# Node features moved from a resident SBUF array to DRAM, with one pair loaded at a time for the transform in both layers

A Trainium2 kernel in raw Bass, reviewed for correctness before it was run.

## The reference

~~~python
import numpy as np
import jax
import jax.numpy as jnp
def _softmax(x, axis=-1):
    return jax.nn.softmax(x, axis=axis)
def _gelu(x):
    return jax.nn.gelu(x, approximate=True)
def _silu(x):
    return jax.nn.silu(x)
def _sigmoid(x):
    return jax.nn.sigmoid(x)
def _layernorm(x, axis=-1, eps=1e-05):
    m = jnp.mean(x, axis=axis, keepdims=True)
    v = jnp.var(x, axis=axis, keepdims=True)
    return (x - m) / jnp.sqrt(v + eps)
def _scatter_add(tgt, idx, src, axis=0):
    return tgt.at[idx].add(src)
def _segment_sum(src, seg, n):
    return jax.ops.segment_sum(src, seg, n)
kernel_name = 'mk_gnn_ffn_d1_gnn_r8_d13a0a'
def setup_inputs(seed: int=0):
    np.random.seed(seed)
    _w = jnp.asarray
    def _rec_inputs():
        import jax
        import jax.numpy as jnp
        _gk = jax.random.key(seed)
        x = -8.776e-05 + 1 * jax.random.normal(jax.random.fold_in(_gk, 1), (6250, 256), jnp.float32)
        _s = jax.random.randint(jax.random.fold_in(_gk, 2), (100000,), 0, 6250, jnp.int32)
        _d = jax.random.randint(jax.random.fold_in(_gk, 3), (100000,), 0, 6250, jnp.int32)
        _loop = jnp.arange(6250, dtype=jnp.int32)
        src = jnp.concatenate([_s, _d, _loop])
        dst = jnp.concatenate([_d, _s, _loop])
        _o = jnp.argsort(dst, stable=True)
        src = src[_o]
        dst = dst[_o]
        edge_type_8 = jax.random.randint(jax.random.fold_in(_gk, 12), (206250,), 0, 8, jnp.int32)
        node_type_5 = jax.random.randint(jax.random.fold_in(_gk, 13), (6250,), 0, 5, jnp.int32)
        return (x, src, dst, edge_type_8, node_type_5)
    x, src, dst, edge_type_8, node_type_5 = _rec_inputs()
    def _L0_gnn_setup():
        import jax, jax.numpy as jnp
        import numpy as np
        N = 2500
        E = 80000
        R = 8
        B = 4
        T = 5
        D = 256
        def _rgcn_conv(x, edge_index, edge_type, basis, comp, root, bias):
            n = x.shape[0]
            W = jnp.einsum('rb,bde->rde', comp, basis)
            h = jnp.einsum('nd,rde->nre', x, W)
            src, dst = (edge_index[0], edge_index[1])
            msg = h[src, edge_type]
            seg = dst * R + edge_type
            sums = jax.ops.segment_sum(msg, seg, num_segments=n * R)
            cnt = jax.ops.segment_sum(jnp.ones((msg.shape[0],), msg.dtype), seg, num_segments=n * R)
            mean = sums / jnp.maximum(cnt, 1.0)[:, None]
            agg = mean.reshape(n, R, -1).sum(axis=1)
            return agg + x @ root + bias
        key = jax.random.key(seed)
        ks = jax.random.split(key, 16)
        s = 0.05
        inp = {'x': jax.random.normal(ks[0], (N, D), jnp.float32), 'edge_index': jax.random.randint(ks[1], (2, E), 0, N), 'node_type': jax.random.randint(ks[2], (N,), 0, T), 'edge_type': jax.random.randint(ks[3], (E,), 0, R), 'basis0': jax.random.normal(ks[4], (B, D, D), jnp.float32) * s, 'comp0': jax.random.normal(ks[5], (R, B), jnp.float32) * s, 'root0': jax.random.normal(ks[6], (D, D), jnp.float32) * s, 'bias0': jnp.zeros((D,), jnp.float32), 'basis1': jax.random.normal(ks[7], (B, D, D), jnp.float32) * s, 'comp1': jax.random.normal(ks[8], (R, B), jnp.float32) * s, 'root1': jax.random.normal(ks[9], (D, D), jnp.float32) * s, 'bias1': jnp.zeros((D,), jnp.float32), 'lin_w': jax.random.normal(ks[10], (T, D, D), jnp.float32) * s, 'lin_b': jnp.zeros((T, D), jnp.float32)}
        return inp
    _L0_gnn_all = _L0_gnn_setup()
    _L0_gnn_in = {k: v for k, v in _L0_gnn_all.items() if k in ('basis0', 'comp0', 'root0', 'bias0', 'basis1', 'comp1', 'root1', 'bias1', 'lin_w', 'lin_b')}
    del _L0_gnn_all
    def _L0_ffn_setup():
        import jax, jax.numpy as jnp
        import numpy as np
        E = 8
        K = 2
        D = 256
        H = 512
        DOUT = 256
        EPS = 1e-05
        key = jax.random.key(seed)
        ks = jax.random.split(key, 9)
        s = 0.02
        return {'x': jax.random.normal(ks[0], (4, 1024, D), jnp.float32), 'gamma': 1.0 + 0.05 * jax.random.normal(ks[1], (D,), jnp.float32), 'beta': 0.05 * jax.random.normal(ks[2], (D,), jnp.float32), 'Wr': 0.01 * jax.random.normal(ks[3], (D, E), jnp.float32), 'br': jnp.zeros((E,), jnp.float32), 'W1': s * jax.random.normal(ks[4], (E, D, H), jnp.float32), 'b1': s * jax.random.normal(ks[5], (E, H), jnp.float32), 'W2': s * jax.random.normal(ks[6], (E, H, DOUT), jnp.float32), 'b2': s * jax.random.normal(ks[7], (E, DOUT), jnp.float32)}
    _L0_ffn_all = _L0_ffn_setup()
    _L0_ffn_in = {k: v for k, v in _L0_ffn_all.items() if k in ('gamma', 'beta', 'Wr', 'br', 'W1', 'b1', 'W2', 'b2')}
    del _L0_ffn_all
    return {'x': x, 'src': src, 'dst': dst, 'edge_type_8': edge_type_8, 'node_type_5': node_type_5, 'L0_gnn_basis0': _L0_gnn_in['basis0'], 'L0_gnn_comp0': _L0_gnn_in['comp0'], 'L0_gnn_root0': _L0_gnn_in['root0'], 'L0_gnn_bias0': _L0_gnn_in['bias0'], 'L0_gnn_basis1': _L0_gnn_in['basis1'], 'L0_gnn_comp1': _L0_gnn_in['comp1'], 'L0_gnn_root1': _L0_gnn_in['root1'], 'L0_gnn_bias1': _L0_gnn_in['bias1'], 'L0_gnn_lin_w': _L0_gnn_in['lin_w'], 'L0_gnn_lin_b': _L0_gnn_in['lin_b'], 'L0_ffn_gamma': _L0_ffn_in['gamma'], 'L0_ffn_beta': _L0_ffn_in['beta'], 'L0_ffn_Wr': _L0_ffn_in['Wr'], 'L0_ffn_br': _L0_ffn_in['br'], 'L0_ffn_W1': _L0_ffn_in['W1'], 'L0_ffn_b1': _L0_ffn_in['b1'], 'L0_ffn_W2': _L0_ffn_in['W2'], 'L0_ffn_b2': _L0_ffn_in['b2']}
def reference(x, src, dst, edge_type_8, node_type_5, L0_gnn_basis0, L0_gnn_comp0, L0_gnn_root0, L0_gnn_bias0, L0_gnn_basis1, L0_gnn_comp1, L0_gnn_root1, L0_gnn_bias1, L0_gnn_lin_w, L0_gnn_lin_b, L0_ffn_gamma, L0_ffn_beta, L0_ffn_Wr, L0_ffn_br, L0_ffn_W1, L0_ffn_b1, L0_ffn_W2, L0_ffn_b2):
    import jax
    import jax.numpy as jnp
    def _L0_gnn_ref(x, edge_index, node_type, edge_type, basis0, comp0, root0, bias0, basis1, comp1, root1, bias1, lin_w, lin_b):
        import jax, jax.numpy as jnp
        import numpy as np
        N = 2500
        E = 80000
        R = 8
        B = 4
        T = 5
        D = 256
        def _rgcn_conv(x, edge_index, edge_type, basis, comp, root, bias):
            n = x.shape[0]
            W = jnp.einsum('rb,bde->rde', comp, basis)
            h = jnp.einsum('nd,rde->nre', x, W)
            src, dst = (edge_index[0], edge_index[1])
            msg = h[src, edge_type]
            seg = dst * R + edge_type
            sums = jax.ops.segment_sum(msg, seg, num_segments=n * R)
            cnt = jax.ops.segment_sum(jnp.ones((msg.shape[0],), msg.dtype), seg, num_segments=n * R)
            mean = sums / jnp.maximum(cnt, 1.0)[:, None]
            agg = mean.reshape(n, R, -1).sum(axis=1)
            return agg + x @ root + bias
        h = jax.nn.relu(_rgcn_conv(x, edge_index, edge_type, basis0, comp0, root0, bias0))
        h = jax.nn.relu(_rgcn_conv(h, edge_index, edge_type, basis1, comp1, root1, bias1))
        ht = jnp.einsum('nd,tde->nte', h, lin_w)
        out = jnp.take_along_axis(ht, node_type[:, None, None], axis=1)[:, 0, :]
        return out + lin_b[node_type]
    def _L0_ffn_ref(x, gamma, beta, Wr, br, W1, b1, W2, b2):
        import jax, jax.numpy as jnp
        import numpy as np
        E = 8
        K = 2
        D = 256
        H = 512
        DOUT = 256
        EPS = 1e-05
        mu = jnp.mean(x, axis=-1, keepdims=True)
        var = jnp.mean(jnp.square(x - mu), axis=-1, keepdims=True)
        xn = (x - mu) * jax.lax.rsqrt(var + EPS) * gamma + beta
        logits = jnp.einsum('bsd,de->bse', xn, Wr) + br
        top_vals, top_idx = jax.lax.top_k(logits, K)
        w = jax.nn.softmax(top_vals, axis=-1)
        w_full = jnp.einsum('bsk,bske->bse', w, jax.nn.one_hot(top_idx, E, dtype=w.dtype))
        y = jnp.zeros(x.shape[:-1] + (DOUT,), x.dtype)
        for e in range(E):
            h = jax.nn.gelu(jnp.einsum('bsd,dh->bsh', xn, W1[e]) + b1[e], approximate=False)
            y_e = jnp.einsum('bsh,hd->bsd', h, W2[e]) + b2[e]
            y = y + y_e * w_full[..., e, None]
        return y
    edge_index = jnp.stack([src, dst])
    x = x + _L0_gnn_ref(_layernorm(x, axis=-1), edge_index, node_type_5, edge_type_8, L0_gnn_basis0, L0_gnn_comp0, L0_gnn_root0, L0_gnn_bias0, L0_gnn_basis1, L0_gnn_comp1, L0_gnn_root1, L0_gnn_bias1, L0_gnn_lin_w, L0_gnn_lin_b)
    x = x + _L0_ffn_ref(_layernorm(x, axis=-1)[None], L0_ffn_gamma, L0_ffn_beta, L0_ffn_Wr, L0_ffn_br, L0_ffn_W1, L0_ffn_b1, L0_ffn_W2, L0_ffn_b2)[0]
    return x
_drawn_inputs = setup_inputs
def setup_inputs(seed=0):
    import zlib
    import numpy as np
    out = dict(_drawn_inputs(seed))
    spreads = {'L0_gnn_bias0': (0.0, 0.1),
     'L0_gnn_bias1': (0.0, 0.1),
     'L0_gnn_lin_b': (0.0, 0.1),
     'L0_ffn_br': (0.0, 0.1)}
    factors = {'L0_ffn_gamma': 6.276, 'L0_ffn_beta': 5.211, 'L0_ffn_b1': 8.0, 'L0_ffn_b2': 4.403}
    for name, (base, spread) in spreads.items():
        noise = np.random.default_rng([zlib.crc32(name.encode()), seed]).standard_normal(out[name].shape)
        drawn = base * np.exp(spread * noise) if base else spread * noise
        out[name] = jnp.asarray(drawn.astype(out[name].dtype))
    for name, factor in factors.items():
        out[name] = (out[name] * factor).astype(out[name].dtype)
    return out
~~~

## The kernel before

This version passed the check below.

Parts that the change does not touch are left out, as marked.

~~~python
from contextlib import ExitStack
import math
import concourse.bass as bass
from concourse import mybir
ALU = mybir.AluOpType
ACT = mybir.ActivationFunctionType
AX = mybir.AxisListType
F32 = mybir.dt.float32
BF16 = mybir.dt.bfloat16
I32 = mybir.dt.int32
U32 = mybir.dt.uint32
P = 128
N, D, E, R, NBASIS, TYPES = 6250, 256, 206250, 8, 4, 5
EXPERTS, HID = 8, 512
EPS = 1e-5
HALVES = D // P
HCH = HID // P
BD = 64
SLOTS = BD * R
BLOCKS = -(-N // BD)
PAIRS = -(-N // P)
NPAD = PAIRS * P
LAST = N - (PAIRS - 1) * P
MEAN = E / N
START = 1
RUN = 3
TILES = 18
CAP = TILES * P
EROWS, ECOLS = 125, E // 125
EWINDOWS = E // CAP + 2
PADLEN, PADROWS = EWINDOWS * CAP - E, 6
PADKEY = float(BLOCKS * SLOTS)
GROUP = 7
GROUPS = PAIRS // GROUP
PARTS = 3
MROWS = (BLOCKS + 1) * SLOTS
SPARE = BLOCKS * SLOTS + P
MIXES = R * NBASIS
STEPS = -(-E // P)
QUADS = SLOTS // P
MCOLS = D + 1
# ... lines 42 to 49 left out
WIN = tile_windows()
HOT_AT = [R * sum(hi - lo for lo, hi in WIN[:k]) for k in range(TILES + 1)]
HOT_MAX = R * max(hi - lo for lo, hi in WIN)
# ... lines 53 to 61 left out
def build(nc, x, src, dst, etype, ntype, basis0, comp0, root0, bias0, basis1, comp1, root1, bias1,
          lin_w, lin_b, gamma, beta, Wr, br, W1, b1, W2, b2, out):
    with ExitStack() as ctx:
        def sb(name, shape, dt):
            return ctx.enter_context(nc.sbuf_tensor(name, shape, dt))
        def sem(name):
            return ctx.enter_context(nc.semaphore(name))
        def dram(name, shape, dt):
            return nc.dram_tensor(name, shape, dt, kind="Internal").ap()
        key_d = dram("key_d", (EWINDOWS * CAP,), F32)
        src_d = dram("src_d", (EWINDOWS * CAP,), F32)
        table = [dram("table0", (NPAD, PARTS * D), BF16), dram("table1", (NPAD, PARTS * D), BF16)]
        idx_d = dram("idx_d", (P, BLOCKS, TILES), I32)
        rel_d = dram("rel_d", (P, BLOCKS, TILES), F32)
        inv_d = dram("inv_d", (BLOCKS, SLOTS), F32)
        sums_d = dram("sums_d", (MROWS, MCOLS), F32)
        featT = sb("featT", [P, HALVES, NPAD], F32)
        slot = sb("slot", [P, TILES, PARTS * D], BF16)
        basis_sb = sb("basis_sb", [P, NBASIS, HALVES, D], F32)
        mixed = sb("mixed", [P, NBASIS, HALVES, P], F32)
        scaled = sb("scaled", [P, HALVES, R, P], F32)
        ffn_w = sb("ffn_w", [P, HALVES * EXPERTS * HID + EXPERTS * HCH * D], F32)
        w1_sb = ffn_w[:, 0:HALVES * EXPERTS * HID].rearrange("p (e k h) -> p e k h", e=EXPERTS, k=HALVES)
        w2_sb = ffn_w[:, HALVES * EXPERTS * HID:].rearrange("p (e c d) -> p e c d", e=EXPERTS, c=HCH)
        linw_sb = sb("linw_sb", [P, TYPES, HALVES, D], F32)
        root_sb = sb("root_sb", [P, HALVES, D], F32)
        wr_sb = sb("wr_sb", [P, HALVES, EXPERTS], F32)
        small = sb("small", [P, 96], F32)
        bias_sb = [small[:, 0:2], small[:, 2:4]]
# ... lines 91 to 105 left out
        inv = sb("inv", [P, 2, SLOTS], F32)
        hcur = sb("hcur", [P, HALVES, P], F32)
        parts = sb("parts", [P, PARTS, D], BF16)
        rest = sb("rest", [P, D], F32)
# ... lines 110 to 117 left out
        mv = sb("mv", [P, 2], F32)
        rstd = sb("rstd", [P, 1], F32)
        idle = sb("idle", [P, 1], F32)
        std = sb("std", [P, 1], F32)
        xnT = sb("xnT", [P, HALVES, P], F32)
        lg = sb("lg", [P, EXPERTS], F32)
        top = sb("top", [P, 8], F32)
        topi = sb("topi", [P, 8], U32)
        topf = sb("topf", [P, 2], F32)
        soft = sb("soft", [P, 4], F32)
        wfull = sb("wfull", [P, 2, EXPERTS], F32)
        wfT = sb("wfT", [EXPERTS, P], F32)
        act = sb("act", [P, 2, HCH, P], F32)
        o = sb("o", [P, D], F32)
        def carve(t, at, n):
            return t[:, at:at + n]
        GW = GROUP * D
        xg = [carve(ffn_w, i * GW, GW).rearrange("p (t d) -> p t d", t=GROUP) for i in range(2)]
        xn = [carve(ffn_w, (2 + i) * GW, GW).rearrange("p (t d) -> p t d", t=GROUP) for i in range(2)]
        grest = carve(ffn_w, 4 * GW, GW).rearrange("p (t d) -> p t d", t=GROUP)
        gparts = [carve(ffn_w, 5 * GW + i * PARTS * GW // 2, PARTS * GW // 2).bitcast(BF16).rearrange(
            "p (t q d) -> p t q d", t=GROUP, q=PARTS) for i in range(2)]
        gvar = sb("gvar", [P, GROUP], F32)
        eps_col = sb("eps_col", [P, 1], F32)
        gstats = sb("gstats", [P, GROUP, 6], F32)
        gmv = sb("gmv", [P, GROUP, 2], F32)
        grstd = sb("grstd", [P, 2, GROUP], F32)
        gshift = sb("gshift", [P, 2, GROUP], F32)
        early = slot[:, :, :].rearrange("p t d -> p (t d)").bitcast(F32)
        raw = early[0:EROWS, 0:3 * ECOLS].bitcast(I32).rearrange("p (a c) -> p a c", a=3)
        win = early[0:BLOCKS, 0:2 * CAP].rearrange("p (a c) -> p a c", a=2)
        late = scaled[:, :, :, :].rearrange("p a r n -> p (a r n)")
        edge_f = [late[0:EROWS, 0:ECOLS],
                  basis_sb[:, :, :, :].rearrange("p b k d -> p (b k d)")[0:EROWS, 0:ECOLS]]
        rows = linw_sb[:, :, :, :].rearrange("p t k d -> p (t k d)")[0:BLOCKS, 0:ECOLS]
        idx_all = carve(ffn_w, 5 * GW + PARTS * GW, BLOCKS * TILES).bitcast(I32).rearrange(
            "p (b t) -> p b t", t=TILES)
        rel_all = hot[:, :, :].rearrange("p a c -> p (a c)").bitcast(F32)[:, 0:BLOCKS * TILES].rearrange(
            "p (b t) -> p b t", t=TILES)
        padt = [inv[0:PADROWS, :, :].rearrange("p a c -> p (a c)")[:, 0:PADLEN // PADROWS],
                act[0:PADROWS, :, :, :].rearrange("p a c n -> p (a c n)")[:, 0:PADLEN // PADROWS]]
        limit_col = sb("limit_col", [P, 1], F32)
        limit_row = x1[:, 0:BLOCKS]
# ... lines 161 to 165 left out
        MW = QUADS * MCOLS
# ... lines 167 to 183 left out
        bank = [ctx.enter_context(nc.psum_tensor(f"bank{i}", [P, 512], F32)) for i in range(8)]
        S = bank[0:2]
        T, T2, C = bank[2], bank[3], bank[4]
        HP = bank[4:6]
        YP = bank[6:8]
# ... lines 189 to 225 left out
        g_T = sem("g_T")
        g_Tc = sem("g_Tc")
        g_out = [sem(f"g_out{i}") for i in range(2)]
        idx_in = [sem(f"idx_in{i}") for i in range(2)]
        gathered = [sem(f"gathered{k}") for k in range(TILES)]
        used = {k: sem(f"used{k}") for k in range(RUN - 1, TILES, RUN)}
        hot_ready = sem("hot_ready")
        sc_ready = sem("sc_ready")
        tr_done = sem("tr_done")
        relu_done = sem("relu_done")
        hT_done = sem("hT_done")
        feat_saved = sem("feat_saved")
        hi_done = sem("hi_done")
        rest_done = sem("rest_done")
        mid_done = sem("mid_done")
        lo_done = sem("lo_done")
        parts_out = sem("parts_out")
        inv_out = sem("inv_out")
        inv_in = [sem(f"inv_in{i}") for i in range(2)]
        node_in = sem("node_in")
        mask_done = sem("mask_done")
        lin_ps = sem("lin_ps")
        lin_acc = sem("lin_acc")
        zn_done = sem("zn_done")
        znT_done = sem("znT_done")
# ... lines 251 to 263 left out
        N_WEIGHTS = 12
# ... lines 265 to 281 left out
        def summed(eng, G, h, back=0):
            eng.wait_ge(used[TILES - 1], G * 2 + (START + h + 1 - back))
        def is_general(eng):
            eng.wait_ge(general_known, 1)
            return eng.value_load(general_i[0:1, 0:1], min_val=0, max_val=1)
        block = ctx.enter_context(nc.Block())
        x_g = x[0:(GROUPS - 1) * GROUP * P, :].rearrange("(g t p) d -> g p t d", t=GROUP, p=P)
        tab_g = table[0].rearrange("(g t p) d -> g p t d", t=GROUP, p=P)
        tab_p = table[1].rearrange("(g p) d -> g p d", p=P)
        inv_p = inv_d.rearrange("(g a) s -> g a s", a=2)
        @block.sync
        def _(sp):
# ... lines 294 to 297 left out
            def load_group(i, g):
                if not isinstance(g, int) or g >= 2:
                    sp.wait_ge(g_norm, g - 1)
                if isinstance(g, int) and g == GROUPS - 1:
                    base = g * GROUP * P
                    sp.dma_start(xg[i][:, 0:GROUP - 1, :], x[base:base + (GROUP - 1) * P, :].rearrange(
                        "(t p) d -> p t d", p=P)).then_inc(xg_in[i], 16)
                    sp.dma_start(xg[i][0:LAST, GROUP - 1, :], x[N - LAST:N, :]).then_inc(xg_in[i], 16)
                else:
                    src_ap = x_g[g] if isinstance(g, int) else x_g[bass.ds(g, 1), :, :, :].rearrange(
# ... lines 308 to 355 left out
            def load_edges(h, G, p):
# ... lines 357 to 359 left out
                with sp.If(general):
                    sp.dma_start(sums_sb[h], sums_d[bass.ds(b * SLOTS, SLOTS), :].rearrange(
                        "(q p) c -> p q c", p=P)).then_inc(sums_in[h], 16)
                with sp.Else():
                    load_tables(h, b)
            def general_sums(layer):
                sp.wait_ge(zeros_made, layer + 1)
                with sp.Fori(layer * (BLOCKS + 1), (layer + 1) * (BLOCKS + 1)) as b:
                    at = b - layer * (BLOCKS + 1)
                    sp.dma_start(sums_d[bass.ds(at * SLOTS, SLOTS), :].rearrange("(p q) c -> p (q c)", p=P),
                                 zeros).then_inc(sums_cleared, 16)
                    sp.wait_ge(sums_cleared, b * 16 + 16)
                    plain()
                with sp.Fori(0, STEPS) as i:
                    for v, a in ((g_key, key_d), (g_srcf, src_d)):
                        sp.dma_start(v, a[bass.ds(i * P, P)].rearrange("(p a) -> p a", a=1)).then_inc(edge_in, 16)
                    sp.wait_ge(added, i * 16 + (layer * STEPS * 16 + 16))
                    plain()
            def load_tables(h, b):
                cut = bass.ds(b, 1)
                sp.dma_start(idx[:, h, :], idx_d[:, cut, :].rearrange("p a t -> p (a t)")).then_inc(idx_in[h], 16)
                sp.dma_start(rel[:, h, :], rel_d[:, cut, :].rearrange("p a t -> p (a t)")).then_inc(idx_in[h], 16)
            def store_inv(p):
                sp.wait_ge(sc_ready, p * 2 + 2)
                sp.dma_start(inv_p[bass.ds(p, 1), :, :], inv[0:1, :, :]).then_inc(inv_out, 16)
            with sp.If(general):
                for i in range(2):
# ... lines 387 to 389 left out
                load_edges(h, 0, 0)
            for i in range(2):
                sp.wait_ge(g_out[i], 16 * (4 - i))
            sp.wait_ge(g_Tc, GROUPS)
            sp.dma_start(linw_sb[:, :, :, :].rearrange("p t k d -> p (t k) d"),
                         lin_w.rearrange("t (k p) d -> p (t k) d", p=P)).then_inc(ffn_in, 16)
            def load_expert(e):
                at = bass.ds(e, 1)
                sp.dma_start(w1_sb[:, at, :, :].rearrange("p e k h -> p (e k) h"),
                             W1[at, :, :].rearrange("e (k p) h -> p (e k) h", p=P)).then_inc(ffn_in, 16)
                sp.dma_start(w2_sb[:, at, :, :].rearrange("p e c d -> p (e c) d"),
                             W2[at, :, :].rearrange("e (c p) d -> p (e c) d", p=P)).then_inc(ffn_in, 16)
            def first_layer(p):
                for h in range(2):
                    load_edges(h, p, p)
                store_inv(p - 1)
            with sp.Fori(1, EXPERTS + 1) as p:
                first_layer(p)
                load_expert(p - 1)
            with sp.Fori(EXPERTS + 1, PAIRS) as p:
                first_layer(p)
            store_inv(PAIRS - 1)
            sp.wait_ge(tr_done, PAIRS)
            sp.dma_start(root_sb[:, :, :], root1.rearrange("(k p) e -> p k e", p=P)).then_inc(basis_in[1], 16)
            sp.dma_start(basis_sb[:, :, :, :].rearrange("p b k e -> p (b k) e"),
                         basis1.rearrange("b (k p) e -> p (b k) e", p=P)).then_inc(basis_in[1], 16)
            sp.wait_ge(inv_out, 16 * PAIRS)
            def load_inv(h, G, p):
                sp.wait_ge(sc_ready, (G * 2 + h) - 1)
                sp.dma_start(inv[:, h, :], inv_p[bass.ds(p, 1), h, :].rearrange(
                    "a s -> (a s)").partition_broadcast(P)).then_inc(inv_in[h], 16)
            def load_nodes(p, n=P):
                sp.wait_ge(lin_acc, START + 6 * p)
                at = bass.ds(p * P, n)
                sp.dma_start(xcur[0:n, :], x[at, :]).then_inc(node_in, 16)
                sp.dma_start(ntcol[0:n, :], ntype[at].rearrange("(p a) -> p a", a=1)).then_inc(node_in, 16)
                sp.dma_start(ntrow[:, 0:n], ntype[at].partition_broadcast(TYPES)).then_inc(node_in, 16)
            with sp.If(general):
                sp.wait_ge(parts_out, 16 * PAIRS)
                general_sums(1)
            for h in range(2):
                load_edges(h, PAIRS, 0)
                load_inv(h, PAIRS, 0)
            with sp.Fori(1, PAIRS) as p:
                for h in range(2):
                    load_edges(h, p + PAIRS, p)
                    load_inv(h, p + PAIRS, p)
                load_nodes(p - 1)
            load_nodes(PAIRS - 1, LAST)
            sp.wait_ge(out_done, 16 * PAIRS)
        @block.gpsimd
        def _(gp):
            def plain():
                gp.sem_inc(pool_waited, 1)
            gp.memset(padt[0], PADKEY)
            gp.memset(padt[1], 0.0).then_inc(s_const, 1)
            gp.memset(ones_f[:, :], 1.0)
            gp.memset(ones_b[:, :], 1.0)
            gp.memset(eps_col[:, :], EPS)
            gp.iota(limit_col[:, :], [[0, 1]], base=0, channel_multiplier=SLOTS,
                    allow_small_or_imprecise_dtypes=True)
# ... lines 451 to 463 left out
            gp.indirect_dma_start(out=rows, out_offset=None, in_=key_d[0:E].rearrange("(p c) -> p c", c=ECOLS),
                                  in_offset=bass.IndirectOffsetOnAxis(ap=row_i[0:BLOCKS, 0:1], axis=0)).then_inc(rows_in, 16)
            gp.wait_ge(start_ready, 1)
            for i, a in enumerate((key_d, src_d)):
                gp.indirect_dma_start(out=win[:, i, :], out_offset=None,
                                      in_=a.rearrange("(p c) -> p c", c=CAP),
                                      in_offset=bass.IndirectOffsetOnAxis(ap=start_i[0:BLOCKS, 0:1], axis=1)).then_inc(win_in, 16)
            def gather(layer, h, k):
                gp.indirect_dma_start(out=slot[:, k, :], out_offset=None, in_=table[layer],
                                      in_offset=bass.IndirectOffsetOnAxis(ap=idx[:, h, k:k + 1], axis=0)).then_inc(gathered[k], 16)
            def gathers(layer, G):
                blocks = [gp.snap(G * 2 + (START + h)) for h in range(2)]
                for h in range(2):
                    n = blocks[h]
                    gp.wait_ge(idx_in[h], G * 32 + 32)
                    for k in range(TILES):
# ... lines 480 to 482 left out
                        if k < TILES - 1:
                            gather(layer, h, k)
                    with gp.If(gp.value_load(last_tile[0:1, bass.ds((G - layer * PAIRS) * 2 + h, 1)], min_val=0,
                                             max_val=1)):
                        gather(layer, h, TILES - 1)
            def general_sums(layer):
# ... lines 489 to 495 left out
                with gp.Fori(0, STEPS) as i:
# ... lines 497 to 499 left out
                    gp.indirect_dma_start(out=g_rows, out_offset=None, in_=table[layer],
                                          in_offset=bass.IndirectOffsetOnAxis(ap=g_src, axis=0)).then_inc(edge_rows, 16)
                    gp.wait_ge(dest_ready, n + 1)
                    plain()
                    gp.wait_ge(edge_sum_out, n + 1)
                    plain()
                    gp.indirect_dma_start(out=sums_d, out_offset=bass.IndirectOffsetOnAxis(ap=g_dest, axis=0),
                                          in_=g_sum, in_offset=None, compute_op=ALU.add).then_inc(added, 16)
                    gp.wait_ge(added, n * 16 + 16)
# ... lines 509 to 523 left out
        def _(act_):
            sc = nc.scalar
            def norm_group(i, g):
                act_.wait_ge(g_var, g + 1)
                sc.activation(gvar[:, :], gvar[:, :], ACT.Sqrt, bias=eps_col[:, :]).then_inc(g_std, 1)
                act_.wait_ge(g_stat, g + 1)
                if not isinstance(g, int) or g >= 2:
                    act_.wait_ge(g_Tc, g - 1)
                    act_.wait_ge(g_rest, g - 1)
                for t in range(GROUP):
                    last = sc.activation(xn[i][:, t, :], xg[i][:, t, :], ACT.Identity,
                                         bias=gshift[:, i, t:t + 1], scale=grstd[:, i, t:t + 1])
                last.then_inc(g_norm, 1)
                act_.wait_ge(g_norm, g + 1)
                if not isinstance(g, int) or g >= 2:
                    act_.wait_ge(g_out[i], 8 * (g - i))
                sc.activation(gparts[i][:, :, 0, :], xn[i], ACT.Copy).then_inc(g_hi, 1)
                for j in range(4):
                    n = min(4, 2 * GROUP - 4 * j) // 2
                    act_.wait_ge(g_T, g * 4 + j + 1)
                    node = g * (GROUP * P) + j * 2 * P
                    for k in range(HALVES):
                        last = sc.activation(featT[:, k, bass.ds(node, n * P)],
                                             bank[j][:, k * n * P:(k + 1) * n * P], ACT.Copy)
                last.then_inc(g_Tc, 1)
            norm_group(0, 0)
            norm_group(1, 1)
            with act_.Fori(1, (GROUPS - 1) // 2) as g2:
                for i in range(2):
                    norm_group(i, g2 * 2 + i)
            norm_group(0, GROUPS - 1)
            act_.wait_ge(weights_in, 16 * N_WEIGHTS)
            def relu(layer, G, p):
                act_.wait_ge(tr_done, G + 1)
                if layer == 0:
                    act_.wait_ge(hT_done, p)
                    act_.wait_ge(feat_saved, p)
                for k in range(HALVES):
                    last = sc.activation(hcur[:, k, :], T[:, k * P:(k + 1) * P], ACT.Relu,
                                         bias=bias_sb[layer][:, k:k + 1])
                last.then_inc(relu_done, 1)
            def publish(p):
                act_.wait_ge(hT_done, p + 1)
                act_.wait_ge(parts_out, p * 16)
                sc.activation(parts[:, 0, :], T2[:, 0:D], ACT.Copy).then_inc(hi_done, 1)
                act_.wait_ge(rest_done, START + p + 1)
                sc.activation(parts[:, 1, :], rest[:, :], ACT.Copy).then_inc(mid_done, 1)
                act_.wait_ge(lo_done, START + p + 1)
                act_.wait_ge(mid_done, START + p + 1)
                act_.dma_start(tab_p[bass.ds(p, 1), :, :].rearrange("a p d -> (a p) d"),
                               parts[:, :, :].rearrange("p q d -> p (q d)")).then_inc(parts_out, 16)
            relu(0, 0, 0)
            publish(0)
            with act_.Fori(1, PAIRS) as p:
                relu(0, p, p)
                publish(p)
            def dense(p, n=P):
                act_.wait_ge(out_done, p * 16)
                relu(1, p + PAIRS, p)
                for i in range(2):
                    act_.wait_ge(ln_var, p * 2 + i + 1)
                    sc.activation(std[:, :], mv[:, 1:2], ACT.Sqrt, bias=eps_col[:, :]).then_inc(ln_std, 1)
                act_.wait_ge(znT_done, START + p + 1)
                for k in range(HALVES):
                    last = sc.activation(xnT[:, k, :], T2[:, k * P:(k + 1) * P], ACT.Identity,
                                         bias=beta_sb[:, k:k + 1], scale=gamma_sb[:, k:k + 1])
                last.then_inc(xnT_done, 1)
                for e in range(EXPERTS):
                    act_.wait_ge(h_ps, p * EXPERTS + e + 1)
                    if e >= 2:
                        act_.wait_ge(y_ps, p * EXPERTS + e - 1)
                    for c in range(HCH):
                        last = sc.activation(act[:, e % 2, c, :], HP[e % 2][:, c * P:(c + 1) * P], ACT.Gelu,
                                             bias=b1_sb[:, e * HCH + c:e * HCH + c + 1])
                    last.then_inc(h_act, 1)
                    if e == 0:
                        act_.wait_ge(margin_done, p + 1)
                        sc.activation(soft[:, 1:2], soft[:, 0:1], ACT.Tanh, scale=0.5).then_inc(tanh_done, 1)
                    if e == 3:
                        act_.wait_ge(wfT_ps, p + 1)
                        sc.activation(wfT[:, :], T2[0:EXPERTS, 256:256 + P], ACT.Copy).then_inc(wfT_done, 1)
                act_.wait_ge(y_acc, (p + 1) * EXPERTS)
                act_.dma_start(out[bass.ds(p * P, n), :], o[0:n, :]).then_inc(out_done, 16)
            dense(0)
            with act_.Fori(1, PAIRS - 1) as p:
# ... lines 609 to 612 left out
        def _(dve):
# ... lines 614 to 628 left out
            B = slice(0, BLOCKS)
# ... lines 630 to 637 left out
            def group_stats(i, g):
                dve.wait_ge(xg_in[i], 8 * (g - i) + 16 + (16 if isinstance(g, int) and g == GROUPS - 1 else 0))
                if not isinstance(g, int) or g >= 1:
                    dve.wait_ge(g_norm, g)
# ... lines 642 to 664 left out
            GL = 3
# ... lines 666 to 731 left out
            def mix_bases(layer, G, nodes, first=0, last_=MIXES):
                if first == 0:
                    if not isinstance(G, int) or G > 0:
                        dve.wait_ge(tr_done, G)
                    dve.wait_ge(sc_ready, G * 2 + nodes.stop // BD)
                for j in range(first, last_):
# ... lines 738 to 761 left out
            def scale(layer, h, G, p):
# ... lines 763 to 767 left out
                    ch.link(v.reciprocal(iv, iv))
                else:
                    dve.wait_ge(inv_in[h], p * 16 + 16)
                if h == 0:
                    dve.wait_ge(mixed_ready, G)
                for k in range(HALVES):
                    last = v.tensor_tensor(
                        scaled[:, k, :, h * BD:(h + 1) * BD].rearrange("p r n -> p n r"),
                        S[k][:, :].rearrange("p (n r) -> p n r", r=R),
                        iv.rearrange("p (n r) -> p n r", r=R), ALU.mult)
                last.then_inc(sc_ready, 1)
            def save(p):
                dve.wait_ge(relu_done, START + p + 1)
                v.tensor_copy(featT[:, :, bass.ds(p * P, P)], hcur[:, :, :]).then_inc(feat_saved, 1)
                dve.wait_ge(hi_done, p + 1)
                dve.wait_ge(mid_done, START + p)
                dve.wait_ge(lo_done, START + p)
                v.tensor_tensor(rest[:, :], T2[:, 0:D], parts[:, 0, :], ALU.subtract).then_inc(rest_done, 1)
                dve.wait_ge(mid_done, START + p + 1)
                v.tensor_tensor(parts[:, 2, :], rest[:, :], parts[:, 1, :], ALU.subtract).then_inc(lo_done, 1)
            def layer_norm(dst_, src_, count):
                plain()
                ch.link(v.bn_stats(stats[:, :], src_))
                plain()
                v.bn_aggr(mv[:, :], stats[:, :]).then_inc(ln_var, 1)
                dve.wait_ge(ln_std, count)
# ... lines 794 to 801 left out
            def typed(p):
                if not isinstance(p, int) or p > 0:
                    dve.wait_ge(y_acc, p * EXPERTS)
                for j in range(TYPES + 1):
# ... lines 806 to 808 left out
                    v.scalar_tensor_tensor(out=x1[:, :], in0=YP[j % 2][:, 0:D], scalar=s, in1=acc[:, :],
                                           op0=ALU.mult, op1=ALU.add).then_inc(lin_acc, 1)
                    dve.wait_ge(lin_acc, START + p * 6 + j + 1)
                dve.wait_ge(znT_done, START + p)
                ch.link(layer_norm(zn[:, :], x1[:, :], p * 2 + 1))
                layer_norm(zn[:, :], zn[:, :], p * 2 + 2).then_inc(zn_done, 1)
# ... lines 815 to 832 left out
            def mix(p, between=lambda e: None):
                for e in range(EXPERTS):
# ... lines 835 to 840 left out
                    if e == 5:
                        dve.wait_ge(b2_ps, p + 1)
                        v.tensor_tensor(o[:, :], o[:, :], T[:, 0:D], ALU.add).then_inc(b2_added, 1)
                        dve.wait_ge(b2_added, START + p + 1)
                    between(e)
            def layer_steps(layer):
# ... lines 847 to 854 left out
                def body(p, more=True):
                    G = p + g0
# ... lines 857 to 910 left out
        def _(pe):
# ... lines 912 to 916 left out
            def turn_group(i, g):
                pe.wait_ge(g_norm, g + 1)
                pe.wait_ge(g_Tc, g)
                for j in range(4):
                    n = min(4, 2 * GROUP - 4 * j) // 2
# ... lines 922 to 968 left out
            def aggregate(layer, h, G, late=()):
                pe.wait_ge(sc_ready, G * 2 + h)
                with pe.If(general):
                    pe.wait_ge(sums_in[h], G * 16 + 16)
                    for q in range(QUADS):
                        at = slice(q * P, (q + 1) * P)
                        if layer == 0:
                            t.matmul(C[:, at], sums_sb[h][:, q, D:MCOLS].broadcast_to([P, P]), ident[:, :],
                                     start=True, stop=True)
                        for f in range(HALVES):
                            last = t.transpose(S[f][:, at], sums_sb[h][:, q, f * P:(f + 1) * P], ident[:, :])
                    last.then_inc(used[TILES - 1], 1)
# ... lines 981 to 984 left out
            def aggregate_fast(layer, h, G, late):
                pe.wait_ge(hot_ready, G * 2 + h + 1)
                full = pe.snap(G * 32 + (h * 16 + 16)) if not isinstance(G, int) else G * 32 + h * 16 + 16
                at = ((G - layer * PAIRS) * 2 + h)
                at = slice(at, at + 1) if isinstance(at, int) else bass.ds(at, 1)
                last_full = pe.value_load(last_count[0:1, layer, at], min_val=16, max_val=32 * BLOCKS)
                for k in range(TILES):
# ... lines 992 to 997 left out
                    if layer == 0:
                        t.matmul(C[:, R * lo:R * hi], ones_b[:, :], oh, start=(k == 0), stop=(k == TILES - 1),
                                 skip_group_check=True)
                    for f in range(HALVES):
                        for q in range(PARTS):
                            last = t.matmul(S[f][:, R * lo:R * hi],
                                            slot[:, k, q * D + f * P:q * D + (f + 1) * P], oh,
                                            start=(k == 0 and q == 0), stop=(k == TILES - 1 and q == PARTS - 1),
                                            skip_group_check=True)
                    if k % RUN == RUN - 1:
                        last.then_inc(used[k], 1)
            def transform(layer, G, p):
                pe.wait_ge(mixed_ready, G + 1)
                if layer == 0:
                    pe.wait_ge(relu_done, START + p)
                else:
                    pe.wait_ge(b2_added, START + p)
                for o_ in range(HALVES):
                    n = 0
                    for k in range(HALVES):
                        t.matmul(T[:, o_ * P:(o_ + 1) * P], root_sb[:, k, o_ * P:(o_ + 1) * P],
                                 featT[:, k, bass.ds(p * P, P)], start=(k == 0), stop=False)
                        for b in range(NBASIS):
                            n += 1
                            last = t.matmul(T[:, o_ * P:(o_ + 1) * P], basis_sb[:, b, k, o_ * P:(o_ + 1) * P],
                                            mixed[:, b, k, :], start=False, stop=(n == NBASIS * HALVES))
                last.then_inc(tr_done, 1)
            def turn(p):
                pe.wait_ge(relu_done, START + p + 1)
                pe.wait_ge(rest_done, START + p)
                for k in range(HALVES):
                    last = t.transpose(T2[:, k * P:(k + 1) * P], hcur[:, k, :], ident[:, :])
                last.then_inc(hT_done, 1)
            def typed(p):
                pe.wait_ge(relu_done, START + p + (PAIRS + 1))
                pe.wait_ge(mask_done, p + 1)
                for j in range(TYPES + 1):
                    if j >= 2:
                        pe.wait_ge(lin_acc, START + p * 6 + (j - 1))
                    Y = YP[j % 2][:, 0:D]
                    if j < TYPES:
                        t.matmul(Y, hcur[:, 0, :], linw_sb[:, j, 0, :], start=True, stop=False)
                        last = t.matmul(Y, hcur[:, 1, :], linw_sb[:, j, 1, :], start=False, stop=True)
                    else:
                        last = t.matmul(Y, tmaskT[:, :], linb_sb[:, :], start=True, stop=True)
                    last.then_inc(lin_ps, 1)
            def turn_normed(p):
                pe.wait_ge(zn_done, p + 1)
                for k in range(HALVES):
                    last = t.transpose(T2[:, k * P:(k + 1) * P], zn[:, k * P:(k + 1) * P], ident[:, :])
                last.then_inc(znT_done, 1)
            def experts(p, between=lambda: None):
                pe.wait_ge(xnT_done, p + 1)
                for k in range(HALVES):
                    t.matmul(T[:, 0:EXPERTS], xnT[:, k, :], wr_sb[:, k, :], start=(k == 0), stop=False)
                t.matmul(T[:, 0:EXPERTS], ones_f[0:1, :], br_sb[:, :], start=False, stop=True).then_inc(lg_done, 1)
                def up(e):
                    if e >= 2:
                        pe.wait_ge(h_act, p * EXPERTS + (e - 1))
                    for c in range(HCH):
                        for k in range(HALVES):
                            last = t.matmul(HP[e % 2][:, c * P:(c + 1) * P], w1_sb[:, e, k, c * P:(c + 1) * P],
                                            xnT[:, k, :], start=(k == 0), stop=(k == HALVES - 1))
                    last.then_inc(h_ps, 1)
                def down(e):
# ... lines 1063 to 1065 left out
                    else:
                        pe.wait_ge(lin_acc, START + p * 6 + 6)
                    for c in range(HCH):
                        last = t.matmul(YP[e % 2][:, 0:D], act[:, e % 2, c, :], w2_sb[:, e, c, :],
                                        start=(c == 0), stop=(c == HCH - 1))
                    last.then_inc(y_ps, 1)
                up(0)
                up(1)
                for e in range(EXPERTS):
# ... lines 1075 to 1082 left out
                    if e == 4:
                        pe.wait_ge(wfT_done, p + 1)
                        t.matmul(T[:, 0:D], wfT[:, :], b2_sb[:, :], start=True, stop=True).then_inc(b2_ps, 1)
            pe.wait_ge(g_Tc, GROUPS)
            pe.wait_ge(weights_in, 16 * N_WEIGHTS)
            with pe.If(general):
# ... lines 1089 to 1093 left out
                aggregate(0, 0, p)
                transform(0, p - 1, p - 1)
                aggregate(0, 1, p)
                turn(p - 1)
            transform(0, PAIRS - 1, PAIRS - 1)
            turn(PAIRS - 1)
            with pe.If(general):
                general_sums(1)
            aggregate(1, 0, PAIRS)
            aggregate(1, 1, PAIRS)
            pe.wait_ge(basis_in[1], 32)
            pe.wait_ge(ffn_in, 16 * (2 * EXPERTS + 1))
            pe.wait_ge(feat_saved, PAIRS)
            with pe.Fori(1, PAIRS) as p:
                transform(1, p + (PAIRS - 1), p - 1)
                aggregate(1, 0, p + PAIRS, ((RUN, lambda: typed(p - 1)), (TILES - RUN, lambda: turn_normed(p - 1))))
                experts(p - 1, lambda: aggregate(1, 1, p + PAIRS))
            transform(1, 2 * PAIRS - 1, PAIRS - 1)
            typed(PAIRS - 1)
            turn_normed(PAIRS - 1)
            experts(PAIRS - 1)
_INS = ['x', 'src', 'dst', 'edge_type_8', 'node_type_5', 'L0_gnn_basis0', 'L0_gnn_comp0', 'L0_gnn_root0',
        'L0_gnn_bias0', 'L0_gnn_basis1', 'L0_gnn_comp1', 'L0_gnn_root1', 'L0_gnn_bias1', 'L0_gnn_lin_w',
        'L0_gnn_lin_b', 'L0_ffn_gamma', 'L0_ffn_beta', 'L0_ffn_Wr', 'L0_ffn_br', 'L0_ffn_W1', 'L0_ffn_b1',
        'L0_ffn_W2', 'L0_ffn_b2']
def kernel(**inputs):
# ... lines 1120 to 1122 left out
    from concourse.bass_utils import run_bass_kernel_spmd as _run
    nc = _bacc.Bacc("TRN2", target_bir_lowering=False, num_devices=1)
    arrays, args = {}, []
    for name in _INS:
        a = _np.ascontiguousarray(inputs[name])
        arrays[f"in_{name}_dram"] = a
        args.append(nc.dram_tensor(f"in_{name}_dram", a.shape, _mybir.dt.from_np(a.dtype), kind="ExternalInput").ap())
    args.append(nc.dram_tensor("out_0_dram", (N, D), _mybir.dt.float32, kind="ExternalOutput").ap())
# ... lines 1131 to 1134 left out
~~~

## The change

The transposed node features no longer stay in SBUF for the whole kernel. The norm stage stages each group in a carved buffer and stores it to `feat_d[0]`, and the first layer stores its relu output straight from `hcur` to `feat_d[1]`. SP then loads one pair of 128 nodes into `feat` before each root matmul. This frees about 48 KiB per partition, part of which is set aside as an enlarged activation buffer.

~~~diff
--- before.py
+++ after.py
@@ -70,13 +70,14 @@
             return nc.dram_tensor(name, shape, dt, kind="Internal").ap()
         key_d = dram("key_d", (EWINDOWS * CAP,), F32)
         src_d = dram("src_d", (EWINDOWS * CAP,), F32)
         table = [dram("table0", (NPAD, PARTS * D), BF16), dram("table1", (NPAD, PARTS * D), BF16)]
+        feat_d = [dram(f"feat{i}_d", (PAIRS, P, HALVES * P), F32) for i in range(2)]
         idx_d = dram("idx_d", (P, BLOCKS, TILES), I32)
         rel_d = dram("rel_d", (P, BLOCKS, TILES), F32)
         inv_d = dram("inv_d", (BLOCKS, SLOTS), F32)
         sums_d = dram("sums_d", (MROWS, MCOLS), F32)
-        featT = sb("featT", [P, HALVES, NPAD], F32)
+        feat = sb("feat", [P, HALVES, P], F32)
         slot = sb("slot", [P, TILES, PARTS * D], BF16)
         basis_sb = sb("basis_sb", [P, NBASIS, HALVES, D], F32)
         mixed = sb("mixed", [P, NBASIS, HALVES, P], F32)
         scaled = sb("scaled", [P, HALVES, R, P], F32)
@@ -126,9 +127,11 @@
         topf = sb("topf", [P, 2], F32)
         soft = sb("soft", [P, 4], F32)
         wfull = sb("wfull", [P, 2, EXPERTS], F32)
         wfT = sb("wfT", [EXPERTS, P], F32)
-        act = sb("act", [P, 2, HCH, P], F32)
+        act_mem = sb("act_mem", [P, 3 * 2 * HCH * P], F32)
+        act, act_hi, act_lo = [act_mem[:, i * 2 * HCH * P:(i + 1) * 2 * HCH * P].rearrange(
+            "p (a c n) -> p a c n", a=2, c=HCH) for i in range(3)]
         o = sb("o", [P, D], F32)
         def carve(t, at, n):
             return t[:, at:at + n]
         GW = GROUP * D
@@ -136,8 +139,9 @@
         xn = [carve(ffn_w, (2 + i) * GW, GW).rearrange("p (t d) -> p t d", t=GROUP) for i in range(2)]
         grest = carve(ffn_w, 4 * GW, GW).rearrange("p (t d) -> p t d", t=GROUP)
         gparts = [carve(ffn_w, 5 * GW + i * PARTS * GW // 2, PARTS * GW // 2).bitcast(BF16).rearrange(
             "p (t q d) -> p t q d", t=GROUP, q=PARTS) for i in range(2)]
+        gfeat = act_mem[:, 2 * HCH * P:2 * HCH * P + GW].rearrange("p (t k n) -> p t k n", t=GROUP, k=HALVES)
         gvar = sb("gvar", [P, GROUP], F32)
         eps_col = sb("eps_col", [P, 1], F32)
         gstats = sb("gstats", [P, GROUP, 6], F32)
         gmv = sb("gmv", [P, GROUP, 2], F32)
@@ -234,8 +238,10 @@
         tr_done = sem("tr_done")
         relu_done = sem("relu_done")
         hT_done = sem("hT_done")
         feat_saved = sem("feat_saved")
+        feat_out = sem("feat_out")
+        feat_in = sem("feat_in")
         hi_done = sem("hi_done")
         rest_done = sem("rest_done")
         mid_done = sem("mid_done")
         lo_done = sem("lo_done")
@@ -398,12 +404,21 @@
                 sp.dma_start(w1_sb[:, at, :, :].rearrange("p e k h -> p (e k) h"),
                              W1[at, :, :].rearrange("e (k p) h -> p (e k) h", p=P)).then_inc(ffn_in, 16)
                 sp.dma_start(w2_sb[:, at, :, :].rearrange("p e c d -> p (e c) d"),
                              W2[at, :, :].rearrange("e (c p) d -> p (e c) d", p=P)).then_inc(ffn_in, 16)
+            def load_feat(layer, p):
+                G = p + layer * PAIRS
+                if not isinstance(G, int) or G > 0:
+                    sp.wait_ge(tr_done, G)
+                sp.dma_start(feat[:, :, :].rearrange("p k n -> p (k n)"),
+                             feat_d[layer][bass.ds(p, 1), :, :].rearrange("a p c -> (a p) c")).then_inc(feat_in, 16)
+            sp.wait_ge(feat_out, 16 * GROUPS)
+            load_feat(0, 0)
             def first_layer(p):
                 for h in range(2):
                     load_edges(h, p, p)
                 store_inv(p - 1)
+                load_feat(0, p)
             with sp.Fori(1, EXPERTS + 1) as p:
                 first_layer(p)
                 load_expert(p - 1)
             with sp.Fori(EXPERTS + 1, PAIRS) as p:
@@ -412,8 +427,10 @@
             sp.wait_ge(tr_done, PAIRS)
             sp.dma_start(root_sb[:, :, :], root1.rearrange("(k p) e -> p k e", p=P)).then_inc(basis_in[1], 16)
             sp.dma_start(basis_sb[:, :, :, :].rearrange("p b k e -> p (b k) e"),
                          basis1.rearrange("b (k p) e -> p (b k) e", p=P)).then_inc(basis_in[1], 16)
+            sp.wait_ge(feat_saved, 16 * PAIRS)
+            load_feat(1, 0)
             sp.wait_ge(inv_out, 16 * PAIRS)
             def load_inv(h, G, p):
                 sp.wait_ge(sc_ready, (G * 2 + h) - 1)
                 sp.dma_start(inv[:, h, :], inv_p[bass.ds(p, 1), h, :].rearrange(
@@ -434,8 +451,9 @@
                 for h in range(2):
                     load_edges(h, p + PAIRS, p)
                     load_inv(h, p + PAIRS, p)
                 load_nodes(p - 1)
+                load_feat(1, p)
             load_nodes(PAIRS - 1, LAST)
             sp.wait_ge(out_done, 16 * PAIRS)
         @block.gpsimd
         def _(gp):
@@ -537,16 +555,21 @@
                 act_.wait_ge(g_norm, g + 1)
                 if not isinstance(g, int) or g >= 2:
                     act_.wait_ge(g_out[i], 8 * (g - i))
                 sc.activation(gparts[i][:, :, 0, :], xn[i], ACT.Copy).then_inc(g_hi, 1)
+                if not isinstance(g, int) or g >= 1:
+                    act_.wait_ge(feat_out, g * 16)
                 for j in range(4):
                     n = min(4, 2 * GROUP - 4 * j) // 2
                     act_.wait_ge(g_T, g * 4 + j + 1)
-                    node = g * (GROUP * P) + j * 2 * P
                     for k in range(HALVES):
-                        last = sc.activation(featT[:, k, bass.ds(node, n * P)],
-                                             bank[j][:, k * n * P:(k + 1) * n * P], ACT.Copy)
+                        last = sc.activation(gfeat[:, 2 * j:2 * j + n, k, :],
+                                             bank[j][:, k * n * P:(k + 1) * n * P].rearrange(
+                                                 "p (a n) -> p a n", a=n), ACT.Copy)
                 last.then_inc(g_Tc, 1)
+                act_.wait_ge(g_Tc, g + 1)
+                act_.dma_start(feat_d[0][bass.ds(g * GROUP, GROUP), :, :].rearrange("t p c -> p t c"),
+                               gfeat.rearrange("p t k n -> p t (k n)")).then_inc(feat_out, 16)
             norm_group(0, 0)
             norm_group(1, 1)
             with act_.Fori(1, (GROUPS - 1) // 2) as g2:
                 for i in range(2):
@@ -556,14 +579,17 @@
             def relu(layer, G, p):
                 act_.wait_ge(tr_done, G + 1)
                 if layer == 0:
                     act_.wait_ge(hT_done, p)
-                    act_.wait_ge(feat_saved, p)
+                    act_.wait_ge(feat_saved, p * 16)
                 for k in range(HALVES):
                     last = sc.activation(hcur[:, k, :], T[:, k * P:(k + 1) * P], ACT.Relu,
                                          bias=bias_sb[layer][:, k:k + 1])
                 last.then_inc(relu_done, 1)
             def publish(p):
+                act_.wait_ge(relu_done, START + p + 1)
+                act_.dma_start(feat_d[1][bass.ds(p, 1), :, :].rearrange("a p c -> (a p) c"),
+                               hcur[:, :, :].rearrange("p k n -> p (k n)")).then_inc(feat_saved, 16)
                 act_.wait_ge(hT_done, p + 1)
                 act_.wait_ge(parts_out, p * 16)
                 sc.activation(parts[:, 0, :], T2[:, 0:D], ACT.Copy).then_inc(hi_done, 1)
                 act_.wait_ge(rest_done, START + p + 1)
@@ -776,10 +802,8 @@
                         S[k][:, :].rearrange("p (n r) -> p n r", r=R),
                         iv.rearrange("p (n r) -> p n r", r=R), ALU.mult)
                 last.then_inc(sc_ready, 1)
             def save(p):
-                dve.wait_ge(relu_done, START + p + 1)
-                v.tensor_copy(featT[:, :, bass.ds(p * P, P)], hcur[:, :, :]).then_inc(feat_saved, 1)
                 dve.wait_ge(hi_done, p + 1)
                 dve.wait_ge(mid_done, START + p)
                 dve.wait_ge(lo_done, START + p)
                 v.tensor_tensor(rest[:, :], T2[:, 0:D], parts[:, 0, :], ALU.subtract).then_inc(rest_done, 1)
@@ -1007,17 +1031,18 @@
                     if k % RUN == RUN - 1:
                         last.then_inc(used[k], 1)
             def transform(layer, G, p):
                 pe.wait_ge(mixed_ready, G + 1)
+                pe.wait_ge(feat_in, G * 16 + 16)
                 if layer == 0:
                     pe.wait_ge(relu_done, START + p)
                 else:
                     pe.wait_ge(b2_added, START + p)
                 for o_ in range(HALVES):
                     n = 0
                     for k in range(HALVES):
                         t.matmul(T[:, o_ * P:(o_ + 1) * P], root_sb[:, k, o_ * P:(o_ + 1) * P],
-                                 featT[:, k, bass.ds(p * P, P)], start=(k == 0), stop=False)
+                                 feat[:, k, :], start=(k == 0), stop=False)
                         for b in range(NBASIS):
                             n += 1
                             last = t.matmul(T[:, o_ * P:(o_ + 1) * P], basis_sb[:, b, k, o_ * P:(o_ + 1) * P],
                                             mixed[:, b, k, :], start=False, stop=(n == NBASIS * HALVES))
@@ -1102,9 +1127,8 @@
             aggregate(1, 0, PAIRS)
             aggregate(1, 1, PAIRS)
             pe.wait_ge(basis_in[1], 32)
             pe.wait_ge(ffn_in, 16 * (2 * EXPERTS + 1))
-            pe.wait_ge(feat_saved, PAIRS)
             with pe.Fori(1, PAIRS) as p:
                 transform(1, p + (PAIRS - 1), p - 1)
                 aggregate(1, 0, p + PAIRS, ((RUN, lambda: typed(p - 1)), (TILES - RUN, lambda: turn_normed(p - 1))))
                 experts(p - 1, lambda: aggregate(1, 1, p + PAIRS))
~~~

## The check

The check is the build for the chip, then a run in the instruction-level simulator with its race detector on. The run must end, and the outputs must be finite and agree with the reference within bounds. The ways it can end:

A. it passes
B. a data race: two accesses to the same memory (SBUF, PSUM or DRAM) that nothing orders, a PSUM bank conflict among them
C. a semaphore race: a wait that different increments can meet, or an increment or clear that is not ordered with a wait and can change what the wait sees
D. deadlock or hang: instructions wait on each other for ever, whether the build finds the cycle, the simulator stops, or the run times out
E. NaN or inf turns up in an output or on the way
F. wrong values: finite, but they differ from the reference by more than the check allows
G. a read of memory that was never written or still holds another tile's data, or an access out of bounds
H. the build refuses the kernel: no space, an operand or instruction that the hardware rules do not allow, or a check of the builder such as low-precision accumulation
I. the chip stops the program with an error

## The review, before the run

The numbers used are PAIRS = 49, GROUP = 7, GROUPS = 7, HALVES = 2, HCH = 4 and GW = 1792.

**`feat`, single buffer.** SP's DMA writes it and PE's root matmul reads it.
- `load_feat` waits `tr_done >= G` before overwriting, so transforms 0..G-1 have finished reading.
- `transform` waits `feat_in >= G * 16 + 16`.
- Loads run G = 0, then 1..48, then 49, then 50..97. That is 98 loads for 98 transforms, in the same order.
- Load G is issued only after transform G-1, which itself waited for load G-1. One DMA is in flight on `feat_in`, so no partial count can satisfy a wait.

**Deadlock through SP's new wait.** This is the place that deserves the least trust, because SP is in order and now stops at `tr_done`.
- Layer 0, trip p: SP issues `load_edges` for both halves of p and `store_inv(p - 1)`, then waits for transform p-1. PE runs that transform after `aggregate(0, 0, p)`, whose edges are already issued, and its features were loaded on trip p-1.
- `mixed_ready` for p-1 needs the scales of p-1. The next edges that SP issues are those of p+1. PE puts transform p-1 before `aggregate(0, 1, p)`, so DVE should have no need of them before that mix. The DVE body is only partly shown.
- Layer 1, trip p: `load_nodes(p - 1)` precedes `load_feat(1, p)`. PE's trip starts with transform p-1, before `aggregate(1, 0, p + PAIRS)`. The mix for p-1 should not need the edges of p+1.
- Between layers, SP waits `feat_saved` for 784. `publish(48)` supplies the last 16 and needs transform 48, whose load is already issued.

**`hcur`.** The store in `publish` follows `act_.wait_ge(relu_done, START + p + 1)`.
- The next layer 0 relu waits `feat_saved, p * 16`, with exactly p stores issued by then.
- Layer 1's relu has no direct wait. The last store is ordered through `feat_saved`, SP, `feat_in`, PE and then `tr_done >= 50`. This chain replaces the deleted PE wait.
- DVE no longer reads `hcur`. `save` still waits `hi_done`, which ACT raises after `hT_done`, so its T2 read stays ordered.

**`gfeat`.** ACT writes it and its own queue stores it.
- The store follows `act_.wait_ge(g_Tc, g + 1)`, and reuse follows `act_.wait_ge(feat_out, g * 16)`. Stores are serial, so the count is unambiguous.
- It covers columns 1024..2816 of a 3072-column `act_mem`. `act` and the `padt[1]` view of it lie in 0..1024, so nothing overlaps. `act_hi` and `act_lo` are unused in the shown code.

**DRAM.** Seven stores of seven tiles fill all 49 rows of `feat_d[0]`, and SP waits for 112 before the first load. `feat_d[1]` gets 49 stores, and SP waits for 784. No row is read unwritten.

**Layout.** For j = 0..3, n is 2, 2, 2, 1, so tiles 2j..2j+n-1 cover 0..6.
- The PSUM view `"p (a n) -> p a n"` gives [128, n, 128], matching `gfeat[:, 2 * j:2 * j + n, k, :]`.
- The row order is (k n) on the norm store, the `hcur` store and the load, so `feat[:, k, :]` equals the old slice.
- The short last tile keeps finite older rows, as before.

**Build.** SBUF drops 50176 bytes per partition and gains 1024 + 8192. Two semaphores are added. Dynamic DRAM slices of this form already appear in `tab_p` and `x_g`. DMA touches SBUF and DRAM only, and ScalarE does the PSUM read, as the Trainium skill's PSUM page requires.

**Numerics.** The same fp32 values are copied, and the matmul order and start/stop flags are unchanged.

The remaining doubt is the hidden code: a leftover use of `featT`, an old-scale wait on `feat_saved`, or an unexpected DVE order.

Chances: A 0.88, B 0.03, C 0.01, D 0.03, E 0.005, F 0.015, G 0.01, H 0.015, I 0.005.

Forecast: A

## The result

The version passed the check.

## Why

It passed in a single run. No earlier try or run with a part left out is shown, so the reasons below come from the code, and every "would have" is not run.

**SP's place in the trip.** In `first_layer(p)`, SP issues `load_edges(h, p, p)` for both halves, then `store_inv(p - 1)`, then `load_feat(0, p)`, which stops at `sp.wait_ge(tr_done, G)` with G = p. On PE, `aggregate(0, 0, p)` comes before `transform(0, p - 1, p - 1)`, which brings `tr_done` to p. The edges that this aggregate needs are already issued, so SP's wait can be met. With `load_feat` first in `first_layer`, SP would wait for transform p-1. That transform stands behind an aggregate whose edges SP had not yet issued, and nothing would move. In layer 1, PE's trip begins with the transform.

**`feat`, one buffer.** Load G waits for G finished transforms, and transform G waits `pe.wait_ge(feat_in, G * 16 + 16)`. There are 49 + 49 loads and 98 transforms, numbered alike by `G = p + layer * PAIRS`. Only one load is in flight, so a count of 16 per load is exact. Without the `tr_done` wait, a load could overwrite `feat` while PE still reads it, and two loads could mix their increments.

**`hcur`, now read by a DMA.** `act_.wait_ge(relu_done, START + p + 1)` holds the store until the relu has written. The next layer 0 relu waits `act_.wait_ge(feat_saved, p * 16)`. The factor matters because a DMA raises its semaphore in pieces that sum to 16. The old bound `p` could be met before the store had finished reading.

**Crossing into layer 1.** The deleted `pe.wait_ge(feat_saved, PAIRS)` protected PE's reads of the relu output. `sp.wait_ge(feat_saved, 16 * PAIRS)` now stands before `load_feat(1, 0)`, and PE waits on `feat_in` for that load. The same chain covers `hcur`: the first layer 1 relu waits for `tr_done` of 50, which needs load 49, which needs all 784 counts. SP's wait orders the store of pair 48 with the load that reads its row of `feat_d[1]`, and with the layer 1 relu that refills `hcur`. The earlier stores are already ordered through the waits of the later layer 0 relus.

**`gfeat`.** The store follows `act_.wait_ge(g_Tc, g + 1)`. Refilling waits `act_.wait_ge(feat_out, g * 16)`. The view spans columns 1024 to 2816 of `act_mem`. `padt[1]` uses columns 0 to 569 of `act`, so the two do not meet.

**Layout.** The PSUM piece for one k is n × 128 columns and is viewed as `"p (a n) -> p a n"`, which places tile `2 * j + a`. Both stores and the load keep (k n) order, so a root matmul sees the values it saw before.

**Not settled.** DVE's step order and the bodies of some waits are left out above, so freedom from deadlock there rests on the pass. Nothing shown says whether the run took the `general` branch. No timing is shown.

## On a chip

The new DRAM round trips rest on full completion counts of 16 with one transfer in flight per semaphore, which the Trainium skill's page on DMA bandwidth and descriptors gives as the sign that data has landed. The simulator pass does not measure whether the added loads and SP's wait on `tr_done` cost time, and no chip run is shown.

## The review in hindsight

The forecast was right. The deciding step was following SP as an in-order engine: "PE runs that transform after `aggregate(0, 0, p)`, whose edges are already issued, and its features were loaded on trip p-1." The buffer counts, 98 loads against 98 transforms with one in flight, closed the other main risk.

Under `hcur`, the review says "This chain replaces the deleted PE wait." That is right. The deleted wait ordered PE's reads of `featT` in layer 1, and through `tr_done` of 50 it also ordered DVE's last copy out of `hcur` before the first layer 1 relu. SP's wait on `feat_saved` for 784 followed by PE's wait on `feat_in` now does both for the new accesses.

The review also says nothing of the `general` branch, whose `general_sums(1)` follows `load_feat(1, 0)` on SP. The remarks that DVE "should" not need later edges were marked as resting on lines left out.

## What to carry to other kernels

When a resident buffer becomes a load per trip on an in-order queue, place the new wait against the consumer's code order: everything the consumer needs from that queue before it frees the buffer must already be issued. When an engine copy becomes a DMA, rescale every wait on its semaphore to 16 per transfer and check that only one transfer counts on it at a time, or that each wait takes the total of all transfers issued on it. When a wait is deleted, name the accesses it ordered and find the new chain for each.
